# A change to a kernel

A Trainium2 kernel in raw Bass. Each change is traced through the code before it is run; then its result is given, and at the end why.

## The inputs

From the reference program:

~~~python
kernel_name = 'mk_adj_preln_d4_adj_r2_7f5823'
~~~

The reference program's inputs, by name, type and shape:

~~~text
x: float32 [4096, 128]
adj: float32 [4096, 4096]
L0_gnn_weight: float32 [128, 128]
L0_gnn_bias: float32 [128]
L1_gnn_beta: float32 [1]
L2_gnn_W: float32 [128, 128]
L2_gnn_b: float32 [128]
L3_gnn_kernels: float32 [2, 128, 64]
L3_gnn_att_kernels: float32 [2, 128]
~~~

## The kernel

This version passes the check below. Parts that the changes do not touch are left out, as marked.

~~~python
from contextlib import ExitStack
import concourse.bass as bass
from concourse import mybir
P = 128
F = 128
N = 4096
T = N // P
HEADS = 2
FH = F // HEADS
NB = 512
J = N // NB
GRID = P // HEADS
CHUNK = 4
CHUNKS = T // CHUNK
KEEP = 32
KEY0 = 134 * P
GATHERS = 4
SAFE = 80.0
LN_EPS = 1e-5
COS_EPS = 1e-7
TINY = 1e-18
F32_MIN = -3.4028234663852886e38
ALU = mybir.AluOpType
ACT = mybir.ActivationFunctionType
# ... lines 25 to 30 left out
AX_X = mybir.AxisListType.X
RMAX = bass.bass_isa.ReduceOp.max
RADD = bass.bass_isa.ReduceOp.add
class Tally:
    def __init__(self, sem):
        self.sem, self.n = sem, 0
    def up(self, ins):
        ins.then_inc(self.sem, 1)
        self.n = self.n + 1
        return ins
    def wait(self, eng):
        eng.wait_ge(self.sem, self.n)
class looped:
    def __init__(self, eng, count, *tallies):
        self.eng, self.count, self.tallies = eng, count, tallies
    def __enter__(self):
        self.cm = self.eng.Fori(0, self.count)
        i = self.cm.__enter__()
        self.base = [t.n for t, _ in self.tallies]
        for (t, per), b in zip(self.tallies, self.base):
            t.n = i * per + b
        return i
    def __exit__(self, *exc):
        r = self.cm.__exit__(*exc)
        for (t, per), b in zip(self.tallies, self.base):
            t.n = b + self.count * per
        return r
def build(nc, x, adj_t, w0, b0, beta, w2t, b2, k3, att, out):
    with ExitStack() as ctx:
        def sb(name, shape, dt):
            return ctx.enter_context(nc.sbuf_tensor(name, shape, dt))
        sems = {}
        def sem(name):
            if name not in sems:
                sems[name] = ctx.enter_context(nc.semaphore(name))
            return sems[name]
        rows_dram = nc.dram_tensor("score_rows", (3, HEADS, N), F32).ap()
        list_dram = nc.dram_tensor("dense_rows", (2 * N, 1), I32).ap()
        table = nc.dram_tensor("v_table", (N + 1, F), F32).ap()
        deg_dram = nc.dram_tensor("deg_rows", (N,), F32).ap()
        adj8 = sb("adj8", [P, T, N], FP8)
        ONE8 = 56.0
        adj_u8 = adj8[:].bitcast(U8)
        arena = sb("arena", [P, 73984 // 4], F32)
        def view(at, nbytes, dt):
            v = arena[:, at // 4:(at + nbytes) // 4]
            return v if dt == F32 else v.bitcast(dt)
        SPLIT_W = 3 * F + 2
        CP_W = HEADS * (FH + 1)
        x0 = view(0, 16384, F32).rearrange("p (i f) -> p i f", f=F)
        ht0 = view(24704, 16384, F32)
        gs = view(0, 24704, BF16).rearrange("p (t c) -> p t c", c=SPLIT_W)
        ring0 = view(41088, 8192, F32).rearrange("p (b c) -> p b c", c=NB)
        STAGES, TQ, NQ = 4, 4, 256
        stage = view(49408, 16384, F32).rearrange("p (s t n) -> p s t n", s=STAGES, n=NQ)
# ... lines 86 to 108 left out
        gs2 = view(32768, 24704, BF16).rearrange("p (t c) -> p t c", c=SPLIT_W)
        vt = view(49408, 16384, F32)
        inv_bc = view(49408, 16384, F32)
        work = view(65792, 8192, F32).rearrange("p (b c) -> p b c", c=NB)
# ... lines 113 to 130 left out
        degp = small[:, 320:352]
# ... lines 132 to 140 left out
        zero_col = misc[:, 8:9]
# ... lines 142 to 161 left out
        ps = ctx.enter_context(nc.psum_tensor("ps", [P, 8, NB], F32))
# ... lines 163 to 165 left out
        def spread(a, t, k=1):
            v = a.rearrange("f (p t) -> f t p", t=T)
            if isinstance(t, int) and k == 1:
                return v[:, t, :]
            return v[:, bass.ds(t, k), :].rearrange("f o p -> f (o p)")
        def spread4(a, g):
            return a.rearrange("f (p t) -> f t p", t=T)[:, bass.ds(g * 4, 4), :]
        QB = N // NQ
        QT = T // TQ
        HB = 4 * NB
        block = ctx.enter_context(nc.Block())
        def wait_reg(eng, s, value):
            eng.wait_ge(s, value)
            eng.sem_inc(sem("waits_passed"), 1)
        def tile(a, i):
            return a[:, bass.ds(i, 1), :].rearrange("p o f -> p (o f)")
        def col(a, i):
            return a[:, bass.ds(i, 1)]
        def blk(a, j, w=NB):
            return a[:, bass.ds(j * w, w)]
        @block.sync
        def _(sp):
            sp.dma_start(x0, x_rows).then_inc(sem("x0_in"), 16)
            for dst, src in ((w0s[:], w0), (w2s[:], w2t),
                             (k3s[:, 0:F].rearrange("p (h f) -> p h f", h=HEADS), k3.rearrange("h d f -> d h f")),
                             (b0s[:], b0.partition_broadcast(P)), (b2s[:], b2.partition_broadcast(P)),
                             (beta_col, beta.partition_broadcast(P))):
                sp.dma_start(dst, src).then_inc(sem("w_in"), 16)
            with sp.Fori(0, QB) as b:
                for q in range(QT):
                    sp.wait_ge(sem("cast"), b * QT + q + 1)
                    sp.dma_start(stage[:, q % STAGES], adj_spread[:, q * TQ:(q + 1) * TQ, bass.ds(b * NQ, NQ)]
                                 ).then_inc(sem(f"adj_in{q % STAGES}"), 16)
            sp.wait_ge(sem("agg0_used"), 2 + T)
            with nc.allow_non_contiguous_dma(reason="one word per node, once"):
                sp.dma_start(deg_dram.rearrange("(i q) -> q i", q=P), degs).then_inc(sem("deg_out"), 16)
            sp.wait_ge(sem("deg_out"), 16)
            sp.dma_start(degp, deg_dram.rearrange("(p t) -> p t", p=P)).then_inc(sem("deg_in"), 16)
            for u in range(2):
                sp.wait_ge(sem(f"v_stored{u}"), 16 * (T // 2))
            sp.wait_ge(sem("key_ps"), CHUNKS * T)
            sp.dma_start(tp, table[0:N].rearrange("(p t) f -> p t f", p=P)).then_inc(sem("tp_in"), 16)
            sp.wait_ge(sem("row_put"), 16 * T)
            sp.dma_start(rows_list, list_dram[0:N].rearrange("n o -> o n")).then_inc(sem("rows_in"), 16)
            sp.wait_ge(sem("pooled"), 1)
            sp.dma_start(xr, x_rows).then_inc(sem("xr_in"), 16)
            sp.wait_ge(sem("x1b"), 1 + J)
            sp.dma_start(work[:, 2, 0:HEADS * F], att.rearrange("h f -> (h f)").partition_broadcast(P)
                         ).then_inc(sem("att_in"), 16)
            sp.wait_ge(sem("rowt"), 1)
            sp.dma_start(rows_dram[0:2].rearrange("r h (i q) -> (r h i) q", q=P), rowt[:, 0, :]
                         ).then_inc(sem("rows_out"), 16)
            sp.dma_start(rows_dram[2].rearrange("h (i q) -> (h i) q", q=P), rowt[2 * T:P, 1, :]
                         ).then_inc(sem("rows_out"), 16)
            sp.wait_ge(sem("rows_out"), 32)
            with sp.Fori(0, J // 2) as j2:
                for u in range(2):
                    sp.wait_ge(sem("x3b"), j2 * 2 + u + 1)
                    sp.dma_start(rows[:, u].rearrange("p r h n -> p (r h) n"),
                                 rows_dram.rearrange("r h n -> (r h) n")[:, bass.ds((j2 * 2 + u) * NB, NB)]
                                 .partition_broadcast(P)).then_inc(sem(f"rows_in{u}"), 16)
            sp.wait_ge(sem("x3"), 1)
            sp.dma_start(out_rows, xr).then_inc(sem("out_stored"), 16)
            sp.wait_ge(sem("out_stored"), 16)
        def dve_front(dve, c, tag, src, ring):
            c.wait(dve)
            for i in range(T):
                c.up(nc.vector.bn_stats(stats[:, i, :], src[:, i, :]))
            c.wait(dve)
            for i in range(T):
                c.up(nc.vector.bn_aggr(mv[:, i, :], stats[:, i, :]))
            c.wait(dve)
            nc.vector.memset(eps_col, LN_EPS).then_inc(sem("var" + tag), 1)
            dve.wait_ge(sem("std" + tag), 1)
            c.up(nc.vector.reciprocal(rstd, rstd))
            c.wait(dve)
            with dve.Fori(0, J // 2) as g2:
                for u in range(2):
                    dve.wait_ge(sem("yt" + tag), g2 * 2 + u + 1)
                    for k in range(4):
                        i = g2 * 8 + u * 4 + k
                        ins = nc.vector.tensor_scalar(ring[:, u, k * F:(k + 1) * F], tile(src, i),
                                                      tile(mv, i)[:, 0:1], col(rstd, i), ALU.subtract, ALU.mult)
                    ins.then_inc(sem("y" + tag), 1)
        def pe_front(pe, tag, ring):
            pe.sem_inc(sem("yt" + tag), 2)
            with pe.Fori(0, J // 2) as g2:
                for u in range(2):
                    pe.wait_ge(sem("y" + tag), g2 * 2 + u + 1)
                    pe.wait_ge(sem("ht" + tag), g2 * 2 + u + 1)
                    for k in range(4):
                        ins = nc.tensor.transpose(ps[:, u, k * F:(k + 1) * F], ring[:, u, k * F:(k + 1) * F], ident[:])
                    ins.then_inc(sem("yt" + tag), 1)
        def act_front(act, tag, dst):
            act.sem_inc(sem("ht" + tag), 2)
            act.wait_ge(sem("var" + tag), 1)
            nc.scalar.activation(rstd, mv[:, :, 1], ACT.Sqrt, bias=eps_col).then_inc(sem("std" + tag), 1)
            with act.Fori(0, J // 2) as g2:
                for u in range(2):
                    act.wait_ge(sem("yt" + tag), g2 * 2 + u + 3)
                    nc.scalar.activation(blk(dst, g2 * 2 + u), ps[:, u, :], ACT.Relu).then_inc(sem("ht" + tag), 1)
        def pe_features(pe, tag, h, w):
            pe.wait_ge(sem("ht" + tag), 2 + J)
            for g2 in range(J // 2):
                for u in range(2):
                    pe.wait_ge(sem("g_read" + tag), g2 * 2 + u + 1)
                    for k in range(4):
                        ins = nc.tensor.matmul(ps[:, 2 + u, k * F:(k + 1) * F], spread(h, g2 * 8 + u * 4 + k), w,
                                               start=True, stop=True)
                    ins.then_inc(sem("g" + tag), 1)
        def act_features(act, tag, ring, dst):
            with act.Fori(0, J // 2) as g2:
                for u in range(2):
                    act.wait_ge(sem("g_read" + tag), g2 * 2 + u + 3)
                    nc.scalar.activation(dst[:, bass.ds(g2 * 8 + u * 4, 4), 0:F],
                                         ring[:, u].rearrange("p (k f) -> p k f", f=F), ACT.Copy
                                         ).then_inc(sem("part1" + tag), 1)
        def dve_features(dve, c, tag, ring, dst, scale):
            dve.sem_inc(sem("g_read" + tag), 2)
            dve.wait_ge(sem("y" + tag), J)
            c.up(nc.vector.memset(dst[:, :, 3 * F], 1.0))
            with looped(dve, J // 2, (c, 6)) as g2:
                for u in range(2):
                    t0 = g2 * 8 + u * 4
                    dve.wait_ge(sem("g" + tag), g2 * 2 + u + 1)
                    for k in range(4):
                        o, i = ring[:, u, k * F:(k + 1) * F], ps[:, 2 + u, k * F:(k + 1) * F]
                        if scale is None:
                            ins = nc.vector.tensor_copy(o, i)
                        else:
                            ins = nc.vector.tensor_scalar(o, i, col(scale, t0 + k), None, ALU.mult)
                    ins.then_inc(sem("g_read" + tag), 1)
                    r = ring[:, u].rearrange("p (k f) -> p k f", f=F)
                    d = [dst[:, bass.ds(t0, 4), s * F:(s + 1) * F] for s in range(3)]
                    dve.wait_ge(sem("part1" + tag), g2 * 2 + u + 1)
                    c.up(nc.vector.tensor_tensor(r, r, d[0], ALU.subtract))
                    c.wait(dve)
                    c.up(nc.vector.tensor_copy(d[1], r))
                    c.wait(dve)
                    c.up(nc.vector.tensor_tensor(d[2], r, d[1], ALU.subtract))
            c.wait(dve)
            nc.vector.memset(zero_col, 0.0).then_inc(sem("split" + tag), 1)
        def pe_aggregate(pe, i, u, tag, src, width, credit_wait):
            pe.wait_ge(sem("agg" + tag + "_used"), credit_wait)
            for t in range(T):
                ins = nc.tensor.matmul(ps[:, u, 0:width], adj8[:, t, i * P:(i + 1) * P], src[:, t, 0:width],
                                       start=(t == 0), stop=(t == T - 1))
            ins.then_inc(sem("agg" + tag), 1)
        @block.gpsimd
        def _(pool):
            nc.gpsimd.memset(ident[:], 0.0).then_inc(sem("id0"), 1)
            nc.gpsimd.memset(ones[:], 1.0).then_inc(sem("id0"), 1)
            nc.gpsimd.iota(grid[:], [[1, GRID]], base=0, channel_multiplier=0,
                           allow_small_or_imprecise_dtypes=True).then_inc(sem("id0"), 1)
            pool.wait_ge(sem("id0"), 3)
            nc.gpsimd.affine_select(out=ident[:], in_=ident[:], compare_op=ALU.not_equal, fill=1.0, base=0,
                                    pattern=[[-1, P]], channel_multiplier=1).then_inc(sem("ident"), 1)
            nc.gpsimd.iota(key_col, [[0, 1]], base=P, channel_multiplier=1,
                           allow_small_or_imprecise_dtypes=True).then_inc(sem("key_col"), 1)
            with pool.Fori(0, T // 2) as b:
                for u in range(2):
                    pool.wait_ge(sem("v"), b * 2 + u + 1)
                    pool.dma_start(table[bass.ds((b * 2 + u) * P, P), :], vring[:, u, :]
                                   ).then_inc(sem(f"v_stored{u}"), 16)
            pool.wait_ge(sem("agg0"), T)
# ... lines 331 to 344 left out
            for i in range(T):
                pool.indirect_dma_start(list_dram, bass.IndirectOffsetOnAxis(pos[:, i:i + 1].bitcast(U32), 0),
                                        ids[:, i:i + 1], None).then_inc(sem("row_put"), 16)
            for u in range(2):
                pool.wait_ge(sem(f"v_stored{u}"), 16 * (T // 2))
            with pool.Fori(0, T) as i:
                turns = pool.value_load(control[0:1, 0, bass.ds(i, 1)], min_val=1, max_val=KEEP // GATHERS)
                before = pool.value_load(control[0:1, 1, bass.ds(i, 1)], min_val=0, max_val=T * KEEP // GATHERS)
                with pool.Fori(0, turns) as k:
                    turn = before + k
                    for half in range(2):
                        h = GATHERS // 2
                        pool.wait_ge(sem("used"), turn * GATHERS + half * h + h)
                        nc.gpsimd.tensor_copy(index_now[:, half * h:(half + 1) * h],
                                              index[:, bass.ds(i, 1), bass.ds(k * GATHERS + half * h, h)].rearrange(
                                                  "p o k -> p (o k)")).then_inc(sem("index_now"), 1)
                        wait_reg(pool, sem("index_now"), turn * 2 + half + 1)
                        for s in range(half * h, (half + 1) * h):
                            pool.indirect_dma_start(gathered[:, s, :], None, table,
                                                    bass.IndirectOffsetOnAxis(index_now[:, s:s + 1].bitcast(U32), 0)
                                                    ).then_inc(sem(f"gathered{s}"), 16)
            pool.wait_ge(sem("inv_bc"), 2 + J)
            pool.wait_ge(sem("neg_eps_inv"), 1)
            for j in range(J):
                for t in range(T):
                    pool.wait_ge(sem("pv1"), j * T + t + 1)
                    nc.gpsimd.tensor_scalar(work[:, t % 4, :], inv_bc[:, j * NB:(j + 1) * NB], neg_eps_inv[:, t:t + 1], 1.0,
                                            ALU.mult, ALU.add).then_inc(sem("den1"), 1)
            pool.wait_ge(sem("trange"), 1)
            nc.gpsimd.partition_all_reduce(trange[:, 4:8], trange[:, 0:4], P, RMAX).then_inc(sem("trange_all"), 1)
            def masks(bounded):
                for g in range(J * T):
                    for h in range(HEADS):
                        w = work3[:, g % 4, h, :]
                        pool.wait_ge(sem(f"exp3_{h}"), g + 1)
                        if bounded:
                            nc.gpsimd.tensor_scalar(w, w, 2.0, 0.0, ALU.min, ALU.max).then_inc(sem("bound3"), 1)
                            pool.wait_ge(sem("bound3"), g * HEADS + h + 1)
                        nc.gpsimd.tensor_tensor(w, w, adj8[:, g % T, g // T * NB:(g // T + 1) * NB], ALU.mult
                                                ).then_inc(sem(f"prob3_{h}"), 1)
            pool.wait_ge(sem("wide"), 1)
            is_wide = pool.value_load(wide[0:1, :], min_val=0, max_val=1)
            with pool.If(is_wide > 0):
                masks(True)
            with pool.If(is_wide < 1):
                masks(False)
        @block.scalar
        def _(act):
            act.sem_inc(sem("cast"), STAGES)
            for q in range(QT):
                act.wait_ge(sem(f"adj_in{q % STAGES}"), 16 * (q // STAGES) + 16)
                nc.scalar.activation(adj_u8[:, q * TQ:(q + 1) * TQ, 0:NQ], stage[:, q % STAGES],
                                     ACT.Copy, scale=ONE8).then_inc(sem("cast"), 1)
            act_front(act, "0", ht0)
            act_features(act, "0", ring0, gs)
            with act.Fori(1, QB) as b:
                for q in range(QT):
                    act.wait_ge(sem(f"adj_in{q % STAGES}"), b * (16 * (QT // STAGES)) + 16 * (q // STAGES) + 16)
                    nc.scalar.activation(adj_u8[:, q * TQ:(q + 1) * TQ, bass.ds(b * NQ, NQ)], stage[:, q % STAGES],
                                         ACT.Copy, scale=ONE8).then_inc(sem("cast"), 1)
            act.sem_inc(sem("vt"), 2)
            with act.Fori(0, J // 2) as g2:
                for u in range(2):
                    act.wait_ge(sem("vt_ps"), g2 * 2 + u + 1)
                    nc.scalar.activation(blk(vt, g2 * 2 + u), ps[:, u, :], ACT.Copy).then_inc(sem("vt"), 1)
            act.wait_ge(sem("rows_in"), 16)
            act.wait_ge(sem("control"), 1)
            count = act.value_load(control[0:1, 2, T - 1:T], min_val=0, max_val=N)
            with act.If(count > 0):
                with act.Fori(0, count) as r:
                    n = act.value_load(rows_list[:, bass.ds(r, 1)], min_val=0, max_val=N - 1)
                    act.wait_ge(sem("mask"), r * 2 + 2)
                    nc.scalar.activation(column[:], adj_u8[:, :, bass.ds(n, 1)].rearrange("p t o -> p (t o)"),
                                         ACT.Copy, scale=1.0 / ONE8).then_inc(sem("column"), 1)
            act_front(act, "1", ht)
            act.sem_inc(sem("hp"), 2)
            with act.Fori(0, J // 2) as g2:
                for u in range(2):
                    act.wait_ge(sem("hp_ps"), g2 * 2 + u + 1)
                    nc.scalar.activation(hp[:, bass.ds(g2 * 8 + u * 4, 4), 0:F],
                                         ps[:, 2 + u].rearrange("p (k f) -> p k f", f=F), ACT.Copy
                                         ).then_inc(sem("hp"), 1)
            act.wait_ge(sem("sumsq"), 1)
            nc.scalar.activation(normp, normp, ACT.Sqrt).then_inc(sem("normp"), 1)
            act.sem_inc(sem("inv_bc"), 2)
            with act.Fori(0, J // 2) as g2:
                for u in range(2):
                    act.wait_ge(sem("inv_ps"), g2 * 2 + u + 1)
                    nc.scalar.activation(spread4(inv_bc, g2 * 2 + u), ps[:, u, :].rearrange("p (k q) -> p k q", k=4),
                                         ACT.Copy).then_inc(sem("inv_bc"), 1)
            nc.scalar.preload_act_table(ACT.Exp)
            act.wait_ge(sem("beta"), 1)
            with act.Fori(0, J) as j:
                with act.Fori(0, T // 4) as tt:
                    for u in range(4):
                        act.wait_ge(sem("cos1"), j * T + tt * 4 + u + 5)
                        nc.scalar.activation(work[:, u, :], work[:, u, :], ACT.Exp, bias=nbeta, scale=beta_col
                                             ).then_inc(sem("exp1"), 1)
            act_front(act, "2", ht)
            act.wait_ge(sem("deg1"), 1)
            nc.scalar.activation(degs, degs, ACT.Sqrt).then_inc(sem("deg_sqrt"), 1)
            nc.scalar.activation(degp, degp, ACT.Sqrt).then_inc(sem("deg_sqrt"), 1)
            act_features(act, "2", work, gs2)
            act_front(act, "3", ht)
            act.sem_inc(sem("cp"), 2)
            with act.Fori(0, T // 4) as g2:
                for u in range(2):
                    t0 = g2 * 4 + u * 2
                    act.wait_ge(sem("cp_ps"), g2 * 2 + u + 1)
                    src = ps[:, 2 + u, 0:2 * (F + 2)].rearrange("p (k f) -> p k f", f=F + 2)
                    dst = cp[:, bass.ds(t0, 2), :, 0:FH]
                    for k in range(2):
                        nc.scalar.activation(cp[:, bass.ds(t0 + k, 1), :, 0:FH].rearrange("p o h f -> p (o h) f"),
                                             src[:, k, 0:F].rearrange("p (h f) -> p h f", h=HEADS), ACT.Copy)
                    nc.scalar.activation(tneigh[:, bass.ds(t0, 2), :], src[:, :, F:F + 2], ACT.Copy
                                         ).then_inc(sem("cp"), 1)
            nc.scalar.preload_act_table(ACT.Exp)
            act.wait_ge(sem("zmax"), 1)
            nc.scalar.activation(cols[:, 1], cols[:, 2], ACT.Exp).then_inc(sem("ezmax"), 1)
            act.wait_ge(sem("cols_ps"), 1)
            nc.scalar.activation(rowt, ps[:, 5, 0:2 * P].rearrange("p (r q) -> p r q", r=2), ACT.Copy
                                 ).then_inc(sem("rowt"), 1)
            def ez(j, b, t, u):
                act.wait_ge(sem("pv3"), j * T + t + 1)
                for h in range(HEADS):
                    ins = nc.scalar.activation(work3[:, u, h, :], rows[:, b, 0, h, :], ACT.Exp,
                                               bias=tile(tneigh, t)[:, h:h + 1])
                ins.then_inc(sem("ez3"), 1)
            def weights(j, t, u):
                for h in range(HEADS):
                    act.wait_ge(sem(f"score3_{h}"), j * T + t + 1)
                    nc.scalar.activation(work3[:, u, h, :], work3[:, u, h, :], ACT.Exp
                                         ).then_inc(sem(f"exp3_{h}"), 1)
            def rows_ready(j, b):
                act.wait_ge(sem(f"rows_in{b}"), (j - b) * 8 + 16)
            def block3(j, b, last):
                with act.Fori(0, T // 4 - 1) as tt:
                    for u in range(4):
                        weights(j, tt * 4 + u, u)
                        ez(j, b, tt * 4 + u + 2, (u + 2) % 4)
                for u in range(4):
                    weights(j, T - 4 + u, u)
                    if u < 2:
                        ez(j, b, T - 2 + u, u + 2)
                    elif not last:
                        if u == 2:
                            rows_ready(j + 1, 1 - b)
                        ez(j + 1, 1 - b, u - 2, u - 2)
# ... lines 493 to 501 left out
        def _(pe):
# ... lines 503 to 506 left out
            pe.wait_ge(sem("split0"), 1)
            def aggregate0(i, t0, t1):
                if t0 == 0:
                    if i % (NQ // P) == 0:
                        pe.wait_ge(sem("cast"), i // (NQ // P) * QT + STAGES + QT)
                    pe.wait_ge(sem("agg0_used"), i + 1)
                for t in range(t0, t1):
                    ins = nc.tensor.matmul(ps[:, i % 2, 0:3 * F + 1], adj8[:, t, i * P:(i + 1) * P], gs[:, t, 0:3 * F + 1],
                                           start=(t == 0), stop=(t == T - 1))
                if t1 == T:
                    ins.then_inc(sem("agg0"), 1)
# ... lines 518 to 531 left out
            pe.wait_ge(sem("flag"), 1)
            nc.tensor.matmul(ps[:, 2, 0:T], tri, flag, start=True, stop=True).then_inc(sem("rank"), 1)
            pe.wait_ge(sem("tp_in"), 16)
            pe.wait_ge(sem("agg0_used"), 2 + T)
# ... lines 536 to 583 left out
            def dots(j, t, u, g):
                pe.wait_ge(sem("cos1"), g + 1)
                nc.tensor.matmul(ps[:, u, :], spread(ht, t), blk(ht, j), start=True, stop=True).then_inc(sem("dot1"), 1)
            def weigh(t, u, g, first, last):
                pe.wait_ge(sem("prob1"), g + 1)
                for s in range(4):
                    ins = nc.tensor.matmul(ps[:, 4 + s, 0:F + 1], work[:, u, s * P:(s + 1) * P], tile(hp, t)[:, 0:F + 1],
                                           start=first, stop=last)
                ins.then_inc(sem("pv1"), 1)
            def block1(j, last_block):
                pe.wait_ge(sem("x1b"), j + 1)
                for t in range(T):
                    weigh(t, t % 4, j * T + t, t == 0, t == T - 1)
                    if t + 4 < T:
                        dots(j, t + 4, t % 4, j * T + t + 4)
                    elif not last_block:
                        dots(j + 1, t + 4 - T, t % 4, j * T + t + 4)
# ... lines 601 to 640 left out
            pe.wait_ge(sem("rowt"), 1)
            pe.sem_inc(sem("pv3"), 4)
            def weigh3(j, b, t, u, first, last):
                for h in range(HEADS):
                    pe.wait_ge(sem(f"prob3_{h}"), j * T + t + 1)
                    for s in range(4):
                        ins = nc.tensor.matmul(ps[:, 4 * b + s, h * CP_W:(h + 1) * CP_W],
                                               work3[:, u, h, s * P:(s + 1) * P],
                                               cp[:, bass.ds(t, 1), :, :].rearrange("p o h f -> p (o h f)"),
                                               start=(first and h == 0), stop=(last and h == 1), skip_group_check=True)
                ins.then_inc(sem("pv3"), 1)
            with pe.Fori(0, J // 2) as j2:
                for b in range(2):
                    j = j2 * 2 + b
                    pe.wait_ge(sem("x3b"), j + 1)
                    for u in range(4):
                        weigh3(j, b, u, u, u == 0, False)
                    with pe.Fori(1, T // 4 - 1) as tt:
                        for u in range(4):
                            weigh3(j, b, tt * 4 + u, u, False, False)
                    for u in range(4):
                        weigh3(j, b, T - 4 + u, u, False, u == 3)
        @block.vector
        def _(dve):
            c = Tally(sem("dve_chain"))
            c.up(nc.vector.memset(zero_col, 0.0))
            dve.wait_ge(sem("ident"), 1)
            c.up(nc.vector.tensor_copy(ident_bf[:], ident[:]))
            dve.wait_ge(sem("x0_in"), 16)
            dve_front(dve, c, "0", x0, ring0)
            dve_features(dve, c, "0", ring0, gs, None)
            dve.wait_ge(sem("key_col"), 1)
            dve.wait_ge(sem("split0"), 1)
            for t in range(T):
                ins = nc.vector.tensor_scalar(key_diag[:, t, :], ident[:], key_col, float(2 ** t), ALU.mult, ALU.mult)
            ins.then_inc(sem("key_diag"), 1)
            dve.wait_ge(sem("w_in"), 16 * 6)
            dve.sem_inc(sem("agg0_used"), 2)
            m = Tally(sem("match_chain"))
            def add0(i, u, stored, step):
                v = vring[:, u, :]
                if step == 0:
                    dve.wait_ge(sem("agg0"), i + 1)
                    if stored is not None:
                        dve.wait_ge(sem(f"v_stored{u}"), stored)
                    c.up(nc.vector.tensor_reduce(v, ps[:, u, 0:3 * F].rearrange("p (s f) -> p f s", s=3), AX_X, ALU.add))
                    nc.vector.tensor_copy(col(degs, i), ps[:, u, 3 * F:3 * F + 1]).then_inc(sem("agg0_used"), 1)
                elif step == 1:
                    c.wait(dve)
                    c.up(nc.vector.tensor_tensor(v, v, b0s[:], ALU.add))
                else:
                    c.wait(dve)
                    nc.vector.tensor_scalar(v, v, 0.0, None, ALU.max).then_inc(sem("v"), 1)
            def keep(i, u, k):
                if k == 0:
                    wait_reg(dve, sem("ranked"), i * CHUNKS + CHUNKS)
                if k == 2 * (KEEP // 8) - 1:
                    m.wait(dve)
                    m.up(nc.vector.tensor_copy(tile(keys, i), best))
                    return
                if k or not isinstance(i, int) or i:
                    wait_reg(dve, m.sem, m.n)
                eight = best[:, k // 2 * 8:(k // 2 + 1) * 8]
                if k % 2 == 0:
                    m.up(nc.vector.max(eight, slots[:, u, :]))
                else:
                    m.up(nc.vector.match_replace(slots[:, u, :], eight, slots[:, u, :], 0.0))
            def rank0(i, u, stored, first=False):
                for k in range(CHUNKS):
                    wait_reg(dve, sem("key_ps"), i * CHUNKS + k + 1)
                    nc.vector.max(slots[:, u, k * 8:(k + 1) * 8], ps[:, 4 + k % 4, :]).then_inc(sem("ranked"), 1)
                    if not first:
                        keep(i - 1, 1 - u, k)
                    if 2 <= k < 5:
                        add0(i, u, stored, k - 2)
# ... lines 716 to 735 left out
            c.wait(dve)
            nc.vector.tensor_tensor(seen, cnt, seen, ALU.subtract).then_inc(sem("flag"), 1)
            flat = index.rearrange("p i k -> p (i k)")
            c.up(nc.vector.tensor_scalar(flat, allk.bitcast(I32), 16, 7, ALU.logical_shift_right,
# ... lines 740 to 792 left out
            def dense_half(r, half):
                if half:
                    dve.wait_ge(sem("mask_used"), r * 2 + 3)
                wait_reg(dve, sem("mask"), r * 2 + half + 3)
                nc.vector.tensor_tensor_reduce(junk, vt[:, half * HB:(half + 1) * HB],
                                               ps[:, 4 * half:4 * half + 4, :].rearrange("p b n -> p (b n)"), 1.0,
                                               rowmax if half else 0.0, ALU.mult, ALU.max,
                                               rowmax2 if half else rowmax).then_inc(sem("mask_used"), 1)
                if half:
                    n = dve.value_load(rows_list[:, bass.ds(r, 1)], min_val=0, max_val=N - 1)
                    dve.wait_ge(sem("mask_used"), r * 2 + 4)
                    nc.vector.tensor_copy(col(dt_, n), rowmax2).then_inc(sem("row_max"), 1)
            with dve.Fori(0, T) as i:
                turns = dve.value_load(control[0:1, 0, bass.ds(i, 1)], min_val=1, max_val=KEEP // GATHERS)
# ... lines 807 to 821 left out
            with dve.If(dense * 2 > every):
                with dve.If((every & 1) > 0):
                    dense_half(every >> 1, 1)
                with dve.Fori((every + 1) >> 1, dense) as r:
                    dense_half(r, 0)
                    dense_half(r, 1)
            nc.vector.memset(zero_col, 0.0).then_inc(sem("pooled"), 1)
            dve.wait_ge(sem("xr_in"), 16)
            dve.sem_inc(sem("x0"), 2)
# ... lines 831 to 849 left out
            c.wait(dve)
            nc.vector.memset(zero_col, 0.0).then_inc(sem("sumsq"), 1)
            c.up(nc.vector.tensor_scalar(nbeta, beta_col, -1.0, None, ALU.mult))
            c.wait(dve)
# ... lines 854 to 858 left out
            c.wait(dve)
            nc.vector.tensor_scalar(neg_eps_inv, normp, -COS_EPS, None, ALU.mult).then_inc(sem("neg_eps_inv"), 1)
            nc.vector.memset(zero_col, 0.0).then_inc(sem("inv"), 1)
            with dve.Fori(0, J // 2) as g2:
                for u in range(2):
                    dve.wait_ge(sem("inv_bc"), g2 * 2 + u + 3)
                    four = spread4(ht, g2 * 2 + u)
                    nc.vector.tensor_tensor(four, four, spread4(inv_bc, g2 * 2 + u), ALU.mult).then_inc(sem("unit"), 1)
            dve.sem_inc(sem("cos1"), 4)
            dve.sem_inc(sem("x1b"), 1)
            with looped(dve, J, (c, 1)) as j:
                with dve.Fori(0, T // 4) as tt:
                    def cosines(u):
                        g = j * T + tt * 4 + u
                        w = work[:, u, :]
                        dve.wait_ge(sem("den1"), g + 1)
                        dve.wait_ge(sem("dot1"), g + 1)
                        nc.vector.tensor_tensor(w, w, ps[:, u, :], ALU.mult).then_inc(sem("cos1"), 1)
                    def masked(u):
                        w = work[:, u, :]
                        dve.wait_ge(sem("exp1"), j * T + tt * 4 + u + 1)
                        nc.vector.tensor_tensor(w, w, adj_u8[:, bass.ds(tt * 4 + u, 1), bass.ds(j * NB, NB)].rearrange(
                            "p o n -> p (o n)"), ALU.mult).then_inc(sem("prob1"), 1)
                    cosines(0)
                    cosines(1)
# ... lines 884 to 889 left out
                dve.wait_ge(sem("pv1"), j * T + T + 4)
                c.up(nc.vector.reciprocal(rinv, ps[:, 4:8, F]))
                c.wait(dve)
                for s in range(4):
                    ins = nc.vector.scalar_tensor_tensor(tile(xr, j * 4 + s), ps[:, 4 + s, 0:F], rinv[:, s:s + 1],
                                                         tile(xr, j * 4 + s), ALU.mult, ALU.add)
                ins.then_inc(sem("x1b"), 1)
            dve.wait_ge(sem("x1b"), 1 + J)
            dve.wait_ge(sem("deg_in"), 16)
            for d in (degs, degp):
                c.up(nc.vector.tensor_scalar(d, d, 1.0, 1e-12, ALU.add, ALU.max))
            c.wait(dve)
            nc.vector.memset(zero_col, 0.0).then_inc(sem("deg1"), 1)
            dve_front(dve, c, "2", xr, work)
            dve.wait_ge(sem("deg_sqrt"), 2)
            for d in (degs, degp):
                c.up(nc.vector.reciprocal(d, d))
            c.wait(dve)
            for t in range(T):
                d = spread(adj8[:, t, :], t)
                c.up(nc.vector.tensor_tensor(d, d, ident[:], ALU.add, saturate=False))
            dve_features(dve, c, "2", work, gs2, degp)
            dve.wait_ge(sem("att_in"), 16)
            for h in range(HEADS):
                for which, dst in ((0, s_col[:, h:h + 1]), (1, k3s[:, F + h:F + h + 1])):
                    c.wait(dve)
                    c.up(nc.vector.tensor_tensor_reduce(work[:, 3, 0:FH], k3s[:, h * FH:(h + 1) * FH],
                                                        work[:, 2, h * F + which * FH:h * F + (which + 1) * FH],
                                                        1.0, 0.0, ALU.mult, ALU.add, dst))
            c.wait(dve)
            nc.vector.memset(zero_col, 0.0).then_inc(sem("att"), 1)
            dve.sem_inc(sem("agg2_used"), 2)
            with looped(dve, T // 2, (c, 4)) as b:
                for u in range(2):
                    i = b * 2 + u
                    a = work[:, u, 0:F]
                    dve.wait_ge(sem("agg2"), i + 1)
                    nc.vector.tensor_reduce(a, ps[:, u, 0:3 * F].rearrange("p (s f) -> p f s", s=3), AX_X, ALU.add
                                            ).then_inc(sem("agg2_used"), 1)
                    dve.wait_ge(sem("agg2_used"), i + 3)
                    c.up(nc.vector.scalar_tensor_tensor(a, a, col(degs, i), b2s[:], ALU.mult, ALU.add))
                    c.wait(dve)
                    c.up(nc.vector.scalar_tensor_tensor(tile(xr, i), a, 0.0, tile(xr, i), ALU.max, ALU.add))
            c.wait(dve)
            dve_front(dve, c, "3", xr, work)
            for t in range(T):
                d = spread(adj8[:, t, :], t)
                c.up(nc.vector.tensor_tensor(d, d, ident[:], ALU.subtract, saturate=False))
            dve.wait_ge(sem("cp"), 2 + T // 2)
            c.up(nc.vector.memset(cp[:, :, :, FH], 1.0))
# ... lines 940 to 942 left out
            c.wait(dve)
            nc.vector.tensor_scalar(trange[:, 2:4], trange[:, 2:4], -1.0, None, ALU.mult).then_inc(sem("trange"), 1)
            dve.wait_ge(sem("trange_all"), 1)
            c.up(nc.vector.tensor_tensor(tstep, trange[:, 4:6], trange[:, 6:8], ALU.add))
# ... lines 947 to 949 left out
            c.wait(dve)
            nc.vector.tensor_scalar(wide, range_max, SAFE, None, ALU.is_gt).then_inc(sem("wide"), 1)
            c.up(nc.vector.tensor_scalar(tstep, tstep, 1.0 / GRID, None, ALU.mult))
            c.wait(dve)
            for h in range(HEADS):
                c.up(nc.vector.tensor_scalar(theta[:, h, :], grid[:], tstep[:, h:h + 1], tmin[:, h:h + 1],
                                             ALU.mult, ALU.add))
            c.wait(dve)
            for t in range(T):
                for h in range(HEADS):
                    c.up(nc.vector.tensor_scalar(ind[:, t, :][:, h * GRID:(h + 1) * GRID], theta[:, h, :],
                                                 tile(tneigh, t)[:, h:h + 1], None, ALU.is_le, saturate=False))
            c.wait(dve)
            nc.vector.memset(zero_col, 0.0).then_inc(sem("ind"), 1)
            for g in range(J):
                dve.wait_ge(sem("cnt"), g + 1)
                c.wait(dve)
                c.up(nc.vector.tensor_scalar(reach, ps[:, g % 2, :], 0.5, None, ALU.is_gt))
                c.wait(dve)
                nc.vector.tensor_reduce(steps[:, 4 * g:4 * g + 4, :], reach.rearrange("p (i h k) -> p i h k", i=4, h=HEADS),
                                        AX_X, ALU.add).then_inc(sem("reach"), 1)
                dve.wait_ge(sem("reach"), g + 1)
            dve.wait_ge(sem("s_ps"), 1)
            s_row, a_row, m_row = (cols[:, r] for r in range(3))
            c.up(nc.vector.tensor_copy(s_row, ps[:, 4, 0:2 * T].rearrange("p (i h) -> p h i", h=HEADS)))
            for h in range(HEADS):
                c.up(nc.vector.tensor_scalar(m_row[:, h, :], steps[:, :, h], tstep[:, h:h + 1], tmin[:, h:h + 1],
                                             ALU.mult, ALU.add))
            c.wait(dve)
            nc.vector.tensor_tensor(m_row, m_row, s_row, ALU.add).then_inc(sem("zmax"), 1)
            dve.wait_ge(sem("ezmax"), 1)
            c.up(nc.vector.tensor_scalar(a_row, a_row, 1.0, -1.0, ALU.min, ALU.add))
            c.wait(dve)
            c.up(nc.vector.tensor_tensor(m_row, m_row, a_row, ALU.max))
            c.wait(dve)
            c.up(nc.vector.tensor_tensor(a_row, s_row, m_row, ALU.subtract))
            c.wait(dve)
            nc.vector.tensor_scalar(m_row, m_row, 1.0, None, ALU.add).then_inc(sem("cols"), 1)
            dve.sem_inc(sem("x3b"), 2)
            def scores(j, b, t, u):
                dve.wait_ge(sem("ez3"), j * T + t + 1)
                nc.vector.scalar_tensor_tensor(work3[:, u], work3[:, u], 1.0, rows[:, b, 2], ALU.min, ALU.subtract
                                               ).then_inc(sem("low3"), 1)
                wait_reg(dve, sem("low3"), j * T + t + 1)
                for h in range(HEADS):
                    w = work3[:, u, h, :]
                    nc.vector.scalar_tensor_tensor(w, rows[:, b, 1, h, :], tile(tneigh, t)[:, h:h + 1], w,
                                                   ALU.add, ALU.max).then_inc(sem(f"score3_{h}"), 1)
            def finish(j, b):
                wait_reg(dve, sem("pv3"), j * T + T + 4)
                for h in range(HEADS):
                    o = h * (CP_W + FH + 1)
                    ins = nc.vector.reciprocal(rinv if h == 0 else rinv2, ps[:, 4 * b:4 * b + 4, o + FH])
                c.up(ins)
                c.wait(dve)
                for s in range(4):
                    for h in range(HEADS):
                        o = h * (CP_W + FH + 1)
                        xt = tile(xr, j * 4 + s)[:, h * FH:(h + 1) * FH]
                        r = (rinv if h == 0 else rinv2)[:, s:s + 1]
                        ins = nc.vector.scalar_tensor_tensor(xt, ps[:, 4 * b + s, o:o + FH], r, xt, ALU.mult, ALU.add)
                ins.then_inc(sem("x3b"), 1)
            def block3(j, b, first):
                for u in range(4):
                    scores(j, b, u, u)
                if not first:
                    finish(j - 1, 1 - b)
                with dve.Fori(1, T // 4) as tt:
                    for u in range(4):
                        scores(j, b, tt * 4 + u, u)
            block3(0, 0, True)
            with looped(dve, J // 2 - 1, (c, 2)) as j2:
                for b in (1, 0):
                    block3(j2 * 2 + 2 - b, b, False)
            block3(J - 1, 1, False)
            finish(J - 1, 1)
            dve.wait_ge(sem("x3b"), 2 + J)
            nc.vector.memset(zero_col, 0.0).then_inc(sem("x3"), 1)
def kernel(**inputs):
    import numpy as _np
    import concourse.bacc as _bacc
    from concourse import mybir as _mybir
    from concourse.bass_utils import run_bass_kernel_spmd as _run
    nc = _bacc.Bacc("TRN2", target_bir_lowering=False, num_devices=1)
    arrays = {
        "x_in": inputs["x"],
        "adj_t": _np.asarray(inputs["adj"]).T,
        "w0": inputs["L0_gnn_weight"],
        "b0": inputs["L0_gnn_bias"],
        "beta": inputs["L1_gnn_beta"],
        "w2t": _np.asarray(inputs["L2_gnn_W"]).T,
        "b2": inputs["L2_gnn_b"],
        "k3": inputs["L3_gnn_kernels"],
# ... lines 1043 to 1045 left out
    args = [nc.dram_tensor(n, a.shape, _mybir.dt.from_np(a.dtype), kind="ExternalInput").ap()
            for n, a in arrays.items()]
    out = nc.dram_tensor("out_0", (4096, 128), _mybir.dt.float32, kind="ExternalOutput").ap()
# ... lines 1049 to 1052 left out
~~~

## The check

Each version is built for the chip and then run in the instruction-level simulator with its race detector on. The run must end, and the outputs must be finite and agree with the reference within bounds. A version can fail by a data race, a semaphore race, a deadlock, NaN or inf, wrong values, a read of memory that it has not written, or a refusal by the build. The simulator fills memory that was never written with NaN and refuses most reads of bytes that still belong to an earlier tile.

## Change 1, to the kernel above

~~~diff
--- before.py
+++ after.py
@@ -273,37 +273,40 @@
                         ins = nc.tensor.matmul(ps[:, 2 + u, k * F:(k + 1) * F], spread(h, g2 * 8 + u * 4 + k), w,
                                                start=True, stop=True)
                     ins.then_inc(sem("g" + tag), 1)
-        def act_features(act, tag, ring, dst):
+        def act_features(act, tag, ring, dst, scale):
+            act.wait_ge(sem("y" + tag), J)
+            act.sem_inc(sem("g_read" + tag), 2)
             with act.Fori(0, J // 2) as g2:
                 for u in range(2):
+                    act.wait_ge(sem("g" + tag), g2 * 2 + u + 1)
+                    act.wait_ge(sem("part3" + tag), g2 * 2 + u + 1)
+                    if scale is None:
+                        ins = nc.scalar.activation(ring[:, u], ps[:, 2 + u, :], ACT.Copy)
+                    else:
+                        for k in range(4):
+                            ins = nc.scalar.activation(ring[:, u, k * F:(k + 1) * F], ps[:, 2 + u, k * F:(k + 1) * F],
+                                                       ACT.Copy, scale=col(scale, g2 * 8 + u * 4 + k))
+                    ins.then_inc(sem("g_read" + tag), 1)
                     act.wait_ge(sem("g_read" + tag), g2 * 2 + u + 3)
                     nc.scalar.activation(dst[:, bass.ds(g2 * 8 + u * 4, 4), 0:F],
                                          ring[:, u].rearrange("p (k f) -> p k f", f=F), ACT.Copy
                                          ).then_inc(sem("part1" + tag), 1)
-        def dve_features(dve, c, tag, ring, dst, scale):
-            dve.sem_inc(sem("g_read" + tag), 2)
+        def dve_features(dve, c, tag, ring, dst):
+            dve.sem_inc(sem("part3" + tag), 2)
             dve.wait_ge(sem("y" + tag), J)
             c.up(nc.vector.memset(dst[:, :, 3 * F], 1.0))
-            with looped(dve, J // 2, (c, 6)) as g2:
-                for u in range(2):
-                    t0 = g2 * 8 + u * 4
-                    dve.wait_ge(sem("g" + tag), g2 * 2 + u + 1)
-                    for k in range(4):
-                        o, i = ring[:, u, k * F:(k + 1) * F], ps[:, 2 + u, k * F:(k + 1) * F]
-                        if scale is None:
-                            ins = nc.vector.tensor_copy(o, i)
-                        else:
-                            ins = nc.vector.tensor_scalar(o, i, col(scale, t0 + k), None, ALU.mult)
-                    ins.then_inc(sem("g_read" + tag), 1)
+            with looped(dve, J // 2, (c, 4)) as g2:
+                for u in range(2):
                     r = ring[:, u].rearrange("p (k f) -> p k f", f=F)
-                    d = [dst[:, bass.ds(t0, 4), s * F:(s + 1) * F] for s in range(3)]
+                    d = [dst[:, bass.ds(g2 * 8 + u * 4, 4), s * F:(s + 1) * F] for s in range(3)]
                     dve.wait_ge(sem("part1" + tag), g2 * 2 + u + 1)
                     c.up(nc.vector.tensor_tensor(r, r, d[0], ALU.subtract))
                     c.wait(dve)
                     c.up(nc.vector.tensor_copy(d[1], r))
                     c.wait(dve)
-                    c.up(nc.vector.tensor_tensor(d[2], r, d[1], ALU.subtract))
-            c.wait(dve)
+                    nc.vector.tensor_tensor(d[2], r, d[1], ALU.subtract).then_inc(sem("part3" + tag), 1)
+            c.wait(dve)
+            dve.wait_ge(sem("part3" + tag), 2 + J)
             nc.vector.memset(zero_col, 0.0).then_inc(sem("split" + tag), 1)
         def pe_aggregate(pe, i, u, tag, src, width, credit_wait):
             pe.wait_ge(sem("agg" + tag + "_used"), credit_wait)
@@ -391,12 +394,15 @@
         @block.scalar
         def _(act):
             act.sem_inc(sem("cast"), STAGES)
-            for q in range(QT):
-                act.wait_ge(sem(f"adj_in{q % STAGES}"), 16 * (q // STAGES) + 16)
-                nc.scalar.activation(adj_u8[:, q * TQ:(q + 1) * TQ, 0:NQ], stage[:, q % STAGES],
-                                     ACT.Copy, scale=ONE8).then_inc(sem("cast"), 1)
+            def casts0(q0, q1):
+                for q in range(q0, q1):
+                    act.wait_ge(sem(f"adj_in{q % STAGES}"), 16 * (q // STAGES) + 16)
+                    nc.scalar.activation(adj_u8[:, q * TQ:(q + 1) * TQ, 0:NQ], stage[:, q % STAGES],
+                                         ACT.Copy, scale=ONE8).then_inc(sem("cast"), 1)
+            casts0(0, QT // 2)
             act_front(act, "0", ht0)
-            act_features(act, "0", ring0, gs)
+            act_features(act, "0", ring0, gs, None)
+            casts0(QT // 2, QT)
             with act.Fori(1, QB) as b:
                 for q in range(QT):
                     act.wait_ge(sem(f"adj_in{q % STAGES}"), b * (16 * (QT // STAGES)) + 16 * (q // STAGES) + 16)
@@ -444,7 +450,8 @@
             act.wait_ge(sem("deg1"), 1)
             nc.scalar.activation(degs, degs, ACT.Sqrt).then_inc(sem("deg_sqrt"), 1)
             nc.scalar.activation(degp, degp, ACT.Sqrt).then_inc(sem("deg_sqrt"), 1)
-            act_features(act, "2", work, gs2)
+            act.wait_ge(sem("deg_inv"), 1)
+            act_features(act, "2", work, gs2, degp)
             act_front(act, "3", ht)
             act.sem_inc(sem("cp"), 2)
             with act.Fori(0, T // 4) as g2:
@@ -668,7 +675,7 @@
             c.up(nc.vector.tensor_copy(ident_bf[:], ident[:]))
             dve.wait_ge(sem("x0_in"), 16)
             dve_front(dve, c, "0", x0, ring0)
-            dve_features(dve, c, "0", ring0, gs, None)
+            dve_features(dve, c, "0", ring0, gs)
             dve.wait_ge(sem("key_col"), 1)
             dve.wait_ge(sem("split0"), 1)
             for t in range(T):
@@ -905,10 +912,11 @@
             for d in (degs, degp):
                 c.up(nc.vector.reciprocal(d, d))
             c.wait(dve)
+            nc.vector.memset(zero_col, 0.0).then_inc(sem("deg_inv"), 1)
             for t in range(T):
                 d = spread(adj8[:, t, :], t)
                 c.up(nc.vector.tensor_tensor(d, d, ident[:], ALU.add, saturate=False))
-            dve_features(dve, c, "2", work, gs2, degp)
+            dve_features(dve, c, "2", work, gs2)
             dve.wait_ge(sem("att_in"), 16)
             for h in range(HEADS):
                 for which, dst in ((0, s_col[:, h:h + 1]), (1, k3s[:, F + h:F + h + 1])):
@@ -986,10 +994,11 @@
             c.wait(dve)
             nc.vector.tensor_scalar(m_row, m_row, 1.0, None, ALU.add).then_inc(sem("cols"), 1)
             dve.sem_inc(sem("x3b"), 2)
-            def scores(j, b, t, u):
+            def low(j, b, t, u):
                 dve.wait_ge(sem("ez3"), j * T + t + 1)
                 nc.vector.scalar_tensor_tensor(work3[:, u], work3[:, u], 1.0, rows[:, b, 2], ALU.min, ALU.subtract
                                                ).then_inc(sem("low3"), 1)
+            def scores(j, b, t, u):
                 wait_reg(dve, sem("low3"), j * T + t + 1)
                 for h in range(HEADS):
                     w = work3[:, u, h, :]
@@ -1009,19 +1018,28 @@
                         r = (rinv if h == 0 else rinv2)[:, s:s + 1]
                         ins = nc.vector.scalar_tensor_tensor(xt, ps[:, 4 * b + s, o:o + FH], r, xt, ALU.mult, ALU.add)
                 ins.then_inc(sem("x3b"), 1)
-            def block3(j, b, first):
+            def block3(j, b, first=False, last=False):
                 for u in range(4):
+                    low(j, b, u + 1, (u + 1) % 4)
                     scores(j, b, u, u)
                 if not first:
                     finish(j - 1, 1 - b)
-                with dve.Fori(1, T // 4) as tt:
+                with dve.Fori(1, T // 4 - 1) as tt:
                     for u in range(4):
+                        low(j, b, tt * 4 + u + 1, (u + 1) % 4)
                         scores(j, b, tt * 4 + u, u)
-            block3(0, 0, True)
+                for u in range(4):
+                    if u < 3:
+                        low(j, b, T - 3 + u, u + 1)
+                    elif not last:
+                        low(j + 1, 1 - b, 0, 0)
+                    scores(j, b, T - 4 + u, u)
+            low(0, 0, 0, 0)
+            block3(0, 0, first=True)
             with looped(dve, J // 2 - 1, (c, 2)) as j2:
                 for b in (1, 0):
-                    block3(j2 * 2 + 2 - b, b, False)
-            block3(J - 1, 1, False)
+                    block3(j2 * 2 + 2 - b, b)
+            block3(J - 1, 1, last=True)
             finish(J - 1, 1)
             dve.wait_ge(sem("x3b"), 2 + J)
             nc.vector.memset(zero_col, 0.0).then_inc(sem("x3"), 1)
~~~

### Trace

1. The hunks in order.
- `act_features` gains `scale`, waits on `y`, `g` and `part3`, increments `g_read`, and now evacuates PSUM banks 2 and 3 into `ring`.
- `dve_features` loses the evacuation, increments `part3`, and its `c` count goes from 6 to 4 per trip.
- The block-0 casts split into `casts0(0, 4)` before the front and `casts0(4, 8)` after the features.
- For tag 2, ACT waits on `deg_inv` and takes `degp` as scale. The DVE raises `deg_inv` with a `zero_col` memset.
- `scores` splits into `low` and `scores`. `block3` issues `low` one tile ahead, across blocks too (`work3`, `rows`, `low3`, `ez3`).

2. `g_read` credits. ACT does `sem_inc(g_read, 2)` and one increment per group. PE waits for 1 and 2 (credits), then for 3, which needs group 0 read, up to 8. The own wait `g2 * 2 + u + 3` is 3 for group 0 and 10 for group 7, and 2+8=10. Only ACT increments this semaphore now, so no two engines compete for a value. Before its credit, PE in any case waits `ht >= 2 + J`, which ACT raises in `act_front` before `act_features`; moving the credit later creates no cycle.

3. Does ACT overwrite `ring` too early? Against PE: `g >= 1` comes from a feature matmul after all transposes, and the Trainium skill's TensorE page states that matmuls start and complete in program order. Against the DVE's normalised writes: `act.wait_ge(sem("y" + tag), J)` gives all 8. Against the DVE split: group 2 (u=0) waits `part3 >= 3`, which is 2 credits plus group 0's `d[2]` subtraction. That subtraction follows, through `c.wait`, the in-place subtract and the copy. All accesses to `ring[:, 0]` are finished. Group 7 waits 8, which is group 5 done, the same u. Closed.

4. Does ACT write `gs` over `x0` that is still needed? `gs` covers bytes 0 to 24704 and `x0` 0 to 16384. The last reads of `x0` are the normalising `tensor_scalar` instructions, whose last raises `y` to 8, and ACT waits for that. For tag 2, `gs2` covers 32768 to 57472, over `inv_bc` from 49408; the DVE reaches `y2` only after block 1 has ended, so the same wait carries that order. The memset of column 3F is disjoint from columns 0:F.

5. DVE counts. Each group has two `c.up` calls, so 2 groups give 4, matching `(c, 4)`. On trip 0 the waits are base+1 to base+4, and on trip 3 base+13 to base+16. `r` is first touched after `part1`, which ACT raises after its own `g_read` wait, so the evacuation has landed. At the end `part3 >= 2 + J` is 10 = 2+8, so `split` now covers the last `d[2]`, which `c` no longer counts. Closed.

6. PSUM. ACT reads bank 2+u after `g`, and PE rewrites that bank only after the matching `g_read`. PE then works in the other bank of the pair. Later uses such as `rank` in bank 2 follow `split0`, which implies every `g_read`. In tag 2 only the last of four activations raises `g_read2`; the Trainium skill's PSUM page calls the ScalarE queue strict FIFO, and one pipeline serves all four. No DVE PSUM access remains in this phase.

7. Does delaying four casts stall SP or PE? `cast` starts at 4 and reaches 8 after `casts0(0, 4)`. SP needs 8 for q=7 of b=0 and 9 for b=1, so it blocks there. `x0_in` and all `w_in` transfers were issued before that loop, so front 0 and features 0 need nothing further from SP. PE first needs `cast >= 12` after `split0`, and ACT runs `casts0(4, 8)` right after its features, reaching 12. For q=4 ACT waits `adj_in0 >= 32`; that DMA was issued only after cast 0, so two transfers never share the semaphore in flight. `stage` (49408 to 65792) is disjoint from `ring0` (to 49280), `gs` and `ht0`.

8. Is `deg_inv` in a cycle? DVE front 2 needs `std2` and `yt2`, which ACT and PE supply. ACT leaves `act_front`, takes the roots and raises `deg_sqrt` to 2. The DVE then inverts, passes `c.wait`, and raises `deg_inv`; ACT waits only after its roots. No cycle. `degp` is complete when ACT reads it. The operand is an fp32 [128,1] SBUF column with a register offset; the ScalarE page gives per-partition pointer scales, and Copy is computed through the affine. `zero_col` receives the same value again from the same engine. The product is the fp32 one formerly made by the DVE.

9. `low` indices with T=32. `low(0,0,0,0)` comes first. The head issues lows 1 to 4 in slots 1,2,3,0 around scores 0 to 3. The loop tt=1..6 issues lows 5 to 28 and scores 4 to 27. The tail issues lows 29, 30, 31 in slots 1,2,3, then tile 0 of the next block, with scores 28 to 31. That is 32 lows per block in order. `wait_reg(low3, j*T+t+1)` is met when low t completes, since all increments come from the DVE in order. Calls run j=0, then 1 to 6 with b equal to j's parity, then 7 with `last`. `finish` still calls `c.up` twice per looped trip.

10. Can `low(t+1)` before `scores(t)` deadlock? ACT issues `ez(t+2)` after `weights(t)`, so `ez(t+1)` needs only scores t-1, already issued. Middle case: `low(4)` precedes `scores(3)`. `ez(4)` needs `weights(2)` and `pv3 >= jT+5`, meaning tile 0 of block j weighed. PE needs `x3b >= j+1` for that, which is `finish(j-2)`, run in block j-1. Closed. The opening `ez` calls are in omitted lines, but the printed loop starts with `ez` of tile 2, so tiles 0 and 1 must precede it.

11. Block crossing. `low(j+1, 1-b, 0, 0)` waits `ez3 >= (j+1)T+1`. ACT issues that `ez` after `weights(T-2)` and `rows_ready(j+1)`. `scores(T-2)` is already issued. Rows for j+1 need `x3b >= j+2`, which is `finish(j-1)`, run early in block j. The DMA is therefore not waiting on `scores(T-1)`. It overwrites `rows[:, 1-b]` after `finish(j-1)`, and every block j-1 read of that half precedes that call. The new low reads it only after ACT saw the DMA finish and raised `ez3`.

12. Slot hazards. `low(t+1)` writes slot (t+1)%4, filled by `ez(t+1)` after `pv3` frees tile t-3; `scores(t)` works in slot t%4. ACT's second exponential waits for `score3`. `finish` waits only on block j-1 tiles, all scored. No race appears.

13. Semaphores grow by three (`part30`, `part32`, `deg_inv`), and no buffer grows. The riskiest new access is the cross-block `low` on `rows[:, 1-b, 2]` before the last `scores`; `rows_ready(j + 1, 1 - b)` ahead of the `ez` that raises `ez3` closes it. The remaining doubt is the builder's acceptance of the register-offset scale. The forecast is a pass.

Verdict before the run: it passes the check (chance of passing: 87 in 100).

### Result

The version passed the check.

## Why change 1 passed

A near version failed with a data race:

~~~text
RaceCondition: Single-core race (core 0)
WRITE(arena) without proper synchronization with prior op READ(arena) which is DVE instruction #93, but this WRITE is only synchronized with DVE instructions through #92.
[cut]
~~~

From that version to this one:

~~~diff
--- before.py
+++ after.py
@@ -294,4 +294,5 @@
         def dve_features(dve, c, tag, ring, dst):
             dve.sem_inc(sem("part3" + tag), 2)
+            dve.wait_ge(sem("y" + tag), J)
             c.up(nc.vector.memset(dst[:, :, 3 * F], 1.0))
             with looped(dve, J // 2, (c, 4)) as g2:
~~~

The easiest place to break is the DVE's own `c.up(nc.vector.memset(dst[:, :, 3 * F], 1.0))`. For tag 0, `dst` is `gs`, bytes 0 to 24704 of `arena`, and `x0` holds bytes 0 to 16384. The memset's column lies at byte t*772+768, so 21 of its 32 elements per partition (t = 0 to 20) fall on `x0`. `dve_front` reads `x0` in its normalising `tensor_scalar` instructions, which do not increment `c`; the last of each four raises `y`. In this version `dve.wait_ge(sem("y" + tag), J)` waits for all 8 groups before the memset.

The near version lacks only that line. Its message reports a WRITE of `arena` against an earlier READ by DVE instruction #93, with synchronisation only through #92. The write is the memset: it is the only write that the missing line guards, since every later write to `gs` waits for `y` or `part1`. Counting executed DVE compute instructions (2 at the start, 32 `bn_stats`, 32 `bn_aggr`, one memset, one reciprocal, then four `tensor_scalar` per group) makes #93 the first `tensor_scalar` of group 6. The coverage through #92 fits too: the DVE's last `yt` wait, for 8, proves only groups 0 to 5 transposed, so the reads of groups 6 and 7 stay open. ACT's own `y` wait orders ACT's writes, and the DVE's `part1` wait comes after the memset, so neither helps it.

The deciding rule comes from the message: a DVE write over bytes that an earlier DVE instruction reads needs a wait or an explicit drain, even on one queue. The Trainium skill's VectorE page shows stale same-engine read-after-write; the effect of this write-after-read on a chip is not run.

The trace in hindsight. The forecast was right. Step 3 used the `y` wait for ACT's ring writes, and steps 9 to 12 closed the `low` reordering; their counts hold (1+4+24+3=32 lows). The place the near version breaks was missed: step 4 asks only about ACT's writes over `x0` and closes the memset with "disjoint from columns 0:F", without testing it against the DVE's reads of `x0` or quoting its wait. Step 10 inferred the opening `ez` calls from omitted lines. The pass settles step 13's doubt about the builder accepting the register-offset scale.

To carry over. When an evacuation moves from one engine to another, check that each engine still writing into a reused arena has its own wait for the last reads of the old data, its own engine's reads included, down to a small memset.
